# A change to a kernel

A Trainium2 kernel in Tile for eight cores. Each change is traced through the code before it is run; then its result is given, and at the end why.

## The inputs

From the reference program:

~~~python
kernel_name = 'mk_seq_preln_d1_jaxref_r8_71c02e'
~~~

The reference program's inputs, by name, type and shape, before any split over the cores:

~~~text
L0_attn_x: bfloat16 [2, 1024, 256]
L0_attn_q_kernel: bfloat16 [256, 256]
L0_attn_k_kernel: bfloat16 [256, 64]
L0_attn_v_kernel: bfloat16 [256, 64]
L0_attn_out_kernel: bfloat16 [256, 256]
L0_ffn_gate_w: bfloat16 [60, 256]
L0_ffn_shared_gate_w: bfloat16 [1, 256]
L0_ffn_w13: bfloat16 [60, 352, 256]
L0_ffn_w2: bfloat16 [60, 256, 176]
L0_ffn_se_gate_up_w: bfloat16 [1408, 256]
L0_ffn_se_down_w: bfloat16 [256, 704]
~~~

## The kernel

This version passes the check below. Parts that the changes do not touch are left out, as marked.

~~~python
import numpy as np
import ml_dtypes
import concourse.bass as bass
from concourse import mybir
BF = mybir.dt.bfloat16
F32 = mybir.dt.float32
ACTF = mybir.ActivationFunctionType
OP = mybir.AluOpType
AX = mybir.AxisListType
SP_ = 16
U_ = 3
CAP = SP_ * U_
CT = CAP // 2
JH = 4
NEG = -1.0e30
POSB = 1.0e30
def input_shard_spec():
    return {"L0_attn_x": ("core_a", None, None)}
def bc(ap, axis, n):
    a = ap.unsqueeze(axis)
    shape = list(a.shape)
    shape[axis] = n
    return a.to_broadcast(shape)
def kernel(tc, ins, outs):
# ... lines 25 to 38 left out
    with ExitStack() as es:
        cp = es.enter_context(tc.sbuf_pool(name="consts", bufs=1))
        wp = es.enter_context(tc.sbuf_pool(name="work", bufs=1))
        pp = es.enter_context(tc.sbuf_pool(name="probs", bufs=3))
        nat = es.enter_context(tc.sbuf_pool(name="nat", bufs=1))
        def sb(shape, dt, name):
            return cp.tile(shape, dt, name=name)
        def nb(shape, dt, name):
            return nat.tile(shape, dt, name=name)
        xo = sb([128, 2, 256], BF, "xo")
        xa = cp.tile([128, 8, 256], BF, name="xa", tag="sh1")
        idbt = sb([128, 128], BF, "idbt")
        uppt = sb([128, 128], BF, "uppt")
        padt = sb([1, 66], BF, "padt")
# ... lines 53 to 60 left out
        nc.scalar.dma_start(out=xo[:], in_=x_d[bass.ds((pid_a % 4) * 256, 256), :].rearrange("(p t) f -> p t f", t=2))
        nc.sync.dma_start(out=wqkv[:, :, 256:320], in_=ins["L0_attn_k_kernel"].rearrange("(c p) n -> p c n", p=128))
        nc.sync.dma_start(out=wqkv[:, :, 320:384], in_=ins["L0_attn_v_kernel"].rearrange("(c p) n -> p c n", p=128))
        nc.sync.dma_start(out=wqkv[:, :, 0:256], in_=ins["L0_attn_q_kernel"].rearrange("(c p) n -> p c n", p=128))
        nc.scalar.preload_act_table_set("natural_log_exp_and_others")
        nc.sync.dma_start(out=xa[:, 3:8, :], in_=xav[:, 3:8, :])
        pid = nc.sync.partition_id()
        q_off = (pid % 4) * 256
        nc.sync.dma_start(out=cq[:], in_=qtab_d[bass.ds(q_off, 256), :].rearrange("(p t) f -> p t f", t=2))
        nc.sync.dma_start(out=ck[:], in_=ktab_d[:, :].rearrange("(p k) f -> p k f", k=8))
        idb = idbt[:]
        dif = sb([128, 128], BF, "dif")
        avgt = sb([128, 128], BF, "avgt")
        onest = sb([128, 128], BF, "onest")
        wext = sb([128, 2, 385], BF, "wext")
        nc.gpsimd.iota(dif[:], pattern=[[1, 128]], base=0, channel_multiplier=-1, allow_small_or_imprecise_dtypes=True)
        nc.gpsimd.memset(avgt[:], 1.0 / 256)
        nc.gpsimd.memset(wext[:, :, 256:257], 1.0 / 256)
        nc.gpsimd.memset(gn[:], 0.0)
        nc.sync.dma_start(out=wo[:], in_=ins["L0_attn_out_kernel"].rearrange("(c p) n -> p c n", p=128))
        nc.sync.dma_start(out=padt[:], in_=pad_d[:, :])
        wA = nb([128, 8, 256], BF, "wA")
        wB = nb([128, 8, 256], BF, "wB")
        wC = nb([128, 8, 256], BF, "wC")
        w2n = nb([128, 8, 2, 176], BF, "w2n")
        sg = nb([128, 11, 256], BF, "sgu")
        sdn = nb([128, 2, 704], BF, "sdn")
        nc.gpsimd.memset(wC[:], 0.0)
        e0 = (pid * 15) // 2
        w13 = ins["L0_ffn_w13"]
        w2 = ins["L0_ffn_w2"]
        seg = ins["L0_ffn_se_gate_up_w"]
        nc.sync.dma_start(out=sg[:, 0:5, :], in_=seg[0:640, :].rearrange("(m p) f -> p m f", p=128))
        nc.sync.dma_start(out=sg[:, 5:10, :], in_=seg[704:1344, :].rearrange("(m p) f -> p m f", p=128))
        nc.sync.dma_start(out=sg[0:64, 10, :], in_=seg[640:704, :])
# ... lines 96 to 107 left out
        nc.sync.dma_start(out=wC[64:112], in_=w13[bass.ds(e0, 8), 304:352, :].rearrange("e p f -> p e f"))
        for dh in range(2):
            nc.sync.dma_start(out=w2n[:, :, dh, :], in_=w2[bass.ds(e0, 8), dh * 128:(dh + 1) * 128, :].rearrange("e p f -> p e f"))
        F1 = 2 * JH * CAP
        PIECES = [(0, 1, 2, 3), (4, 5), (6, 7)]
        PIECE_OF = {e: (k, n) for k, es_ in enumerate(PIECES) for n, e in enumerate(es_)}
        xs = [sb([128, 8, F1], BF, f"xs{h}") for h in range(2)]
        xr = [sb([128, 8, F1], BF, f"xr{h}") for h in range(2)]
        yr = [sb([8 * SP_, len(p_) * U_ * 256], BF, f"yr{h}") for h, p_ in enumerate(PIECES)]
        ob = [sb([128, 256], BF, f"ob{i}") for i in range(2)]
        ev = [sb([128, 8, 256], BF, f"ev{i}") for i in range(2)]
        NP = len(PIECES)
        cc = es.enter_context(tc.collective(
            replica_groups=[list(range(8))],
            shared_outs=[b[:] for b in xr + yr + ev], sems=4 + NP))
        kpad = cp.tile([128, 8, 4, 32], BF, name="kpad", tag="shd")
        qpad = sb([128, 2, 4, 4, 32], BF, "qpad")
        vaug = sb([128, 8, 4, 17], BF, "vaug")
        nc.gpsimd.memset(vaug[:, :, :, 16:17], 1.0)
        nc.gpsimd.memset(onest[:], 1.0)
        mhalf = sb([128, 1], F32, "mhalf")
        nc.gpsimd.memset(mhalf[:], -0.5)
        T13 = sb([128, 8, 2, 368], BF, "T13")
        T2a = sb([128, 8, 256], BF, "T2a")
        T2b = sb([112, 8, 256], BF, "T2b")
        SG = sb([128, 2, 11, 128], BF, "SGT")
        SD = sb([128, 6, 256], BF, "SDT")
        GT = sb([128, 2, 66], BF, "GT")
        hs = sb([128, 6, 256], BF, "hs")
        hhi = [sb([112, 8 * CAP], BF, f"hhi{b}") for b in range(2)]
        iot = sb([128, CT, 64], BF, "iot")
        nc.gpsimd.iota(iot[:], pattern=[[1, CT], [0, 64]], base=1, channel_multiplier=0, allow_small_or_imprecise_dtypes=True)
        nc.gpsimd.memset(GT[:, :, 65:66], -1.0 / 256)
        nc.gpsimd.memset(T2b[0:64], 0.0)
        nc.gpsimd.memset(SD[0:64, 5, :], 0.0)
        nc.gpsimd.memset(hs[0:64, 5, :], 0.0)
        for b in range(2):
            nc.gpsimd.memset(hhi[b][0:64], 0.0)
        PE_ACT = {mybir.EngineType.PE, mybir.EngineType.Activation}
# ... lines 147 to 152 left out
        xT = cp.tile([128, 8, 2, 128], BF, name="xT", tag="sh2")
        KT = sb([128, 8, 128], BF, "KT")
        QT = sb([128, 2, 512], BF, "QT")
        kvs = cp.tile([128, 5, 128], F32, name="kvs", tag="sh0")
        q1s = sb([128, 256], F32, "q1s")
        COL = {("q", 0): 0, ("q", 1): 4}
        for kt in range(8):
            COL[("k", kt)] = 1 + kt if kt < 3 else 2 + kt
        def sumsq(col, src):
            nc.scalar.activation(scr[:], src, ACTF.Square, accum_out=ms[:, col:col + 1])
        P0 = tc.tile_pool(name="ps0", bufs=1, space=bass.MemoryType.PSUM)
        p0 = P0.__enter__()
        tpa = p0.tile([128, 3, 2, 128], BF, name="tpa", tag="b0")
        mps = p0.tile([128, 512], F32, name="mps", tag="b1")
        tpo = p0.tile([128, 2, 2, 128], BF, name="tpo", tag="b3")
        tpc = p0.tile([128, 2, 128], BF, name="tpc", tag="b4")
        pq1 = p0.tile([128, 512], F32, name="pq1", tag="b5")
        pka = p0.tile([128, 512], F32, name="pka", tag="b6")
        pq0 = p0.tile([128, 512], F32, name="pq0", tag="b7")
        kva = pka[:, 0:387].rearrange("p (k f) -> p k f", k=3)
        def kv_mm(view, k0, n):
            for k in range(n):
                for c in range(2):
                    nc.tensor.matmul(view[:, k, :], xT[:, k0 + k, c, :], wext[:, c, 256:385],
                                     start=(k == 0 and c == 0), stop=(c == 1), skip_group_check=True)
        def q_mm(dst, i):
            for c in range(2):
                nc.tensor.matmul(dst[:, 0:257], xTo[:, i, c, :], wext[:, c, 0:257], start=(c == 0), stop=(c == 1))
        def kmean(view):
            return view[:, :, 0:1].rearrange("p k o -> p (k o)")
# ... lines 183 to 186 left out
        def bn(i, src):
            bs = wp.tile([128, 6], F32, name=f"bn{i}")
            nc.vector.bn_stats(bs[:], src)
            return bs
        def powers(lo, hi):
            nc.scalar.activation(lt[:, :, lo:hi], st[:, :, lo:hi], ACTF.Ln)
            nc.scalar.activation(rs[:, :, lo:hi], lt[:, :, lo:hi], ACTF.Exp, scale=-0.5)
        def rope_k(k0, n, view, col):
            cs = wp.tile([128, n, 32], F32, name=f"cs{k0}")
            nc.vector.tensor_tensor(cs[:], ck[:, k0:k0 + n, :], bc(rs[:, 1, col:col + n], 2, 32), OP.mult)
            v = view.rearrange("p k (h f) -> p k h f", f=16)
            r1 = wp.tile([128, n, 4, 16], F32, name=f"r1k{k0}")
            r2 = wp.tile([128, n, 4, 16], F32, name=f"r2k{k0}")
            nc.vector.tensor_tensor(r1[:], v, bc(cs[:, :, 0:16], 2, 4), OP.mult)
            nc.vector.tensor_tensor(r2[:, :, :, 0:8], v[:, :, :, 8:16], bc(cs[:, :, 16:24], 2, 4), OP.mult)
            nc.vector.tensor_tensor(r2[:, :, :, 8:16], v[:, :, :, 0:8], bc(cs[:, :, 24:32], 2, 4), OP.mult)
            nc.vector.tensor_tensor(kpad[:, k0:k0 + n, :, 0:16], r1[:], r2[:], OP.add)
        def v_scale(k0, n, view, col):
            rv = bc(rs[:, 0, col:col + n], 2, 64).rearrange("p k (h f) -> p k h f", f=16)
            nc.vector.tensor_tensor(vaug[:, k0:k0 + n, :, 0:16], view.rearrange("p k (h f) -> p k h f", f=16), rv, OP.mult)
        def rope_q(i, v):
            cs = wp.tile([128, 32], F32, name=f"csq{i}")
            nc.vector.tensor_scalar(cs[:], cq[:, i, :], rs[:, 1, COL[("q", i)]:COL[("q", i)] + 1], None, OP.mult)
            r1 = wp.tile([128, 16, 16], F32, name="q1")
            r2 = wp.tile([128, 16, 16], F32, name="q2")
            nc.vector.tensor_tensor(r1[:], v, bc(cs[:, 0:16], 1, 16), OP.mult)
            nc.vector.tensor_tensor(r2[:, :, 0:8], v[:, :, 8:16], bc(cs[:, 16:24], 1, 16), OP.mult)
            nc.vector.tensor_tensor(r2[:, :, 8:16], v[:, :, 0:8], bc(cs[:, 24:32], 1, 16), OP.mult)
            nc.vector.tensor_tensor(
                qpad[:, i, :, :, 0:16].rearrange("p g k f -> p k g f"),
                r1[:].rearrange("p (k g) f -> p k g f", k=4),
                r2[:].rearrange("p (k g) f -> p k g f", k=4), OP.add)
        def k_transpose(tk, k0, n):
            for k in range(n):
                nc.tensor.transpose(tk[:, k, :], kpad[:, k0 + k].rearrange("p k f -> p (k f)"), idb)
            nc.vector.tensor_copy(KT[:, k0:k0 + n, :], tk[:])
        def q_transpose(tq, i, eng):
            for g in range(4):
                nc.tensor.transpose(tq[:, g * 128:(g + 1) * 128], qpad[:, i, g].rearrange("p k f -> p (k f)"), idb)
            evac(eng, QT[:, i, :], tq[:])
        def evac(eng, dst, src):
            if eng is nc.scalar:
                nc.scalar.copy(dst, src)
            else:
                nc.vector.tensor_copy(dst, src)
        def late_k_stats():
            ve = st[:, 0, 5:10]
            nc.vector.tensor_tensor(m2b[:], m2b[:], m2b[:], OP.mult)
            nc.vector.tensor_scalar(ve, ms[:, 5:10], 1.0 / 256, 1e-5, OP.mult, OP.add)
            nc.vector.tensor_reduce(st[:, 1, 5:10], sqk[:, 3:8, :], AX.X, OP.add)
            nc.vector.tensor_tensor(ve, ve, m2b[:, 1:6], OP.subtract)
            nc.vector.tensor_tensor(st[:, 1, 5:10], st[:, 1, 5:10], ve, OP.add)
        def late_q_stats():
            b_ = bn(4, xo[:, 1, :])
            mv1 = wp.tile([128, 2], F32, name="mv1")
            nc.vector.bn_aggr(mv1[:], b_[:])
            nc.vector.tensor_scalar(st[:, 0, 4:5], mv1[:, 1:2], 1e-5, None, OP.add)
            nc.vector.scalar_tensor_tensor(scr[:], q1s[:], 3906.25, q1s[:], OP.mult, OP.mult)
            nc.vector.tensor_reduce(st[:, 1, 4:5], scr[:], AX.X, OP.add)
            nc.vector.tensor_tensor(st[:, 1, 4:5], st[:, 1, 4:5], st[:, 0, 4:5], OP.add)
        order = ExitStack()
        order.enter_context(tc.manual_schedule(engines=PE_ACT | {mybir.EngineType.DVE}))
        if True:
            nc.vector.memset(kpad[:], 0.0)
            nc.vector.tensor_scalar(idbt[:], dif[:], 0.0, None, OP.is_equal)
            nc.vector.memset(qpad[:], 0.0)
            nc.vector.tensor_scalar(uppt[:], dif[:], 0.0, None, OP.is_gt)
            bns = [bn(k, xa[:, k, :]) for k in range(3)]
            for kt in range(3):
                for c in range(2):
                    nc.tensor.transpose(tpa[:, kt, c, :], xa[:, kt, c * 128:(c + 1) * 128], idb)
            nc.scalar.copy(xT[:, 0:3], tpa[:])
            mpk = p0.tile([128, 128], F32, name="mpk", tag="b2")
            for c in range(2):
                nc.tensor.matmul(mpk[:], avgt[:], wqkv[:, c, 256:384], start=(c == 0), stop=(c == 1))
            b_ = bn(3, xo[:, 0, :])
            for c in range(2):
                nc.vector.tensor_tensor(wext[:, c, 257:385], wqkv[:, c, 256:384], mpk[:], OP.subtract)
            for i in range(2):
                for c in range(2):
                    nc.tensor.transpose(tpo[:, i, c, :], xo[:, i, c * 128:(c + 1) * 128], idb)
            nc.scalar.copy(xTo[:], tpo[:])
            for c in range(2):
                nc.tensor.matmul(mps[:, 0:256], avgt[:], wqkv[:, c, 0:256], start=(c == 0), stop=(c == 1))
            kv_mm(kva, 0, 3)
            for k in range(3):
# ... lines 273 to 277 left out
            nc.vector.tensor_reduce(st[:, 1, 1:4], sqk[:, 0:3, :], AX.X, OP.add)
            nc.vector.tensor_tensor(st[:, 1, 1:4], st[:, 1, 1:4], st[:, 0, 1:4], OP.add)
            q_mm(pq0, 0)
            sumsq(COL[("k", 3)], xa[:, 3, :])
            nc.scalar.activation(scr[:], pq0[:, 0:256], ACTF.Square, scale=62.5, accum_out=st[:, 1, 0:1])
            powers(1, 4)
            sumsq(COL[("k", 4)], xa[:, 4, :])
            nc.vector.bn_aggr(mvs[:, 0, :], b_[:])
            nc.vector.tensor_scalar(st[:, 0, 0:1], mvs[:, 0, 1:2], 1e-5, None, OP.add)
            nc.vector.tensor_tensor(st[:, 1, 0:1], st[:, 1, 0:1], st[:, 0, 0:1], OP.add)
            powers(0, 1)
            tpb = p0.tile([128, 4, 2, 128], BF, name="tpb", tag="b2")
            for kt in range(4):
                for c in range(2):
                    nc.tensor.transpose(tpb[:, kt, c, :], xa[:, 3 + kt, c * 128:(c + 1) * 128], idb)
            for c in range(2):
                nc.tensor.transpose(tpc[:, c, :], xa[:, 7, c * 128:(c + 1) * 128], idb)
            nc.scalar.copy(xT[:, 3:7], tpb[:])
            nc.scalar.copy(xT[:, 7], tpc[:])
            sumsq(COL[("k", 5)], xa[:, 5, :])
            rope_k(0, 3, kva[:, :, 1:65], 1)
            pkb = p0.tile([128, 512], F32, name="pkb", tag="b3")
            pkc = p0.tile([128, 512], F32, name="pkc", tag="b4")
            kvb = pkb[:, 0:387].rearrange("p (k f) -> p k f", k=3)
            kvc = pkc[:, 0:258].rearrange("p (k f) -> p k f", k=2)
            tk = p0.tile([128, 3, 128], BF, name="tk", tag="b0")
            tq = p0.tile([128, 512], BF, name="tq", tag="b1")
            for k in range(3):
                nc.tensor.transpose(tk[:, k, :], kpad[:, k].rearrange("p k f -> p (k f)"), idb)
            nc.scalar.copy(KT[:, 0:3, :], tk[:])
            sumsq(COL[("k", 6)], xa[:, 6, :])
            sumsq(COL[("k", 7)], xa[:, 7, :])
            kv_mm(kvb, 3, 3)
            nc.scalar.activation(sqk[:, 3:6, :], kvb[:, :, 1:65], ACTF.Square, scale=125.0)
            kv_mm(kvc, 6, 2)
            nc.scalar.activation(sqk[:, 6:8, :], kvc[:, :, 1:65], ACTF.Square, scale=125.0)
            rope_q(0, pq0[:, 0:256].rearrange("p (h f) -> p h f", f=16))
            nc.vector.tensor_copy(m2b[:, 1:4], kmean(kvb))
            nc.vector.tensor_copy(m2b[:, 4:6], kmean(kvc))
            q_transpose(tq, 0, nc.vector)
            q_mm(pq1, 1)
            nc.scalar.copy(kvs[:, 0:3, :], kvb[:, :, 1:129])
            nc.scalar.copy(kvs[:, 3:5, :], kvc[:, :, 1:129])
            late_k_stats()
            powers(5, 10)
            nc.scalar.copy(q1s[:], pq1[:, 0:256])
            v_scale(0, 3, kva[:, :, 65:129], 1)
        P0.__exit__(None, None, None)
        PA = tc.tile_pool(name="psA", bufs=1, space=bass.MemoryType.PSUM, reuse_waits="tile")
        ps = pm = PA.__enter__()
        MB = [2]
        sumG = sb([128, 65], F32, "sumG")
        def tr(p, off, n, src, rows=128):
            nc.tensor.transpose(p[0:n, off:off + rows], src, idb[0:rows, 0:rows])
        def job_gate():
            def ev_(p, eng):
                for c in range(2):
                    evac(eng, GT[:, c, 0:64].rearrange("p (j d) -> p d j", d=8), p[:, c * 128:c * 128 + 64].rearrange("p (d j) -> p d j", d=8))
                    evac(eng, GT[:, c, 64:65], p[:, c * 128 + 64:c * 128 + 65])
            return [lambda p, c=c: tr(p, c * 128, 128, gn[:, c * 128:(c + 1) * 128]) for c in range(2)], ev_
        def job_w13(e, c):
            cs_ = slice(c * 128, (c + 1) * 128)
            return [lambda p: tr(p, 0, 128, wA[:, e, cs_]), lambda p: tr(p, 128, 128, wB[:, e, cs_]),
                    lambda p: tr(p, 256, 128, wC[0:112, e, cs_], 112)], \
                lambda p, eng: evac(eng, T13[:, e, c, :], p[:, 0:368])
        def job_w2(e):
            def ev_(p, eng):
                evac(eng, T2a[:, e, :], p[:, 0:256])
                evac(eng, T2b[64:112, e, :], p[64:112, 256:512])
            return [lambda p, dh=dh, b=b: tr(p, b * 256 + dh * 128, 128 - 16 * b, w2n[:, e, dh, 64 * b:64 * b + 128 - 16 * b])
                    for b in range(2) for dh in range(2)], ev_
        def job_sg(m0, n):
            return [lambda p, c=c, m=m: tr(p, (c * n + m) * 128, 128, sg[:, m0 + m, c * 128:(c + 1) * 128]) for c in range(2) for m in range(n)], \
                lambda p, eng: evac(eng, SG[:, :, m0:m0 + n, :], p[:, 0:n * 256].rearrange("p (c m q) -> p c m q", c=2, m=n))
        def job_sd(m0):
            def ev_(p, eng):
                if m0 < 4:
                    evac(eng, SD[:, m0:m0 + 2, :], p[:, 0:512].rearrange("p (m q) -> p m q", m=2))
                else:
                    evac(eng, SD[:, 4, :], p[:, 0:256])
                    evac(eng, SD[64:128, 5, :], p[64:128, 256:512])
            return [lambda p, m=m, dh=dh, lo=(m0 + m) * 128 if m0 + m < 5 else 576: tr(p, m * 256 + dh * 128, 128, sdn[:, dh, lo:lo + 128])
                    for m in range(2) for dh in range(2)], ev_
        jobs = [job_gate(), job_sg(0, 2), job_sg(2, 2), job_sg(4, 2), job_sg(6, 2), job_sg(8, 2), job_sg(10, 1)]
# ... lines 362 to 366 left out
        def small_job():
            if jobs:
                t_ = pm.tile([128, 512], BF, name="tw", tag="M", bufs=MB[0])
                trs, ev_ = jobs.pop(0)
                for f in trs:
                    f(t_[:])
                ev_(t_[:], nc.vector)
        def open_batch():
            t_ = ps.tile([128, 6, 512], BF, name="tws", tag="SA")
            room.extend(t_[:, b, :] for b in range(6))
        def work(n):
            for _ in range(n):
                if jobs:
                    if not room:
                        open_batch()
                    v = room.pop(0)
                    trs, ev_ = jobs.pop(0)
                    for f in trs:
                        f(v)
                    batch.append((ev_, v))
        def flush(*engs):
            for a, (ev_, v) in enumerate(batch):
                ev_(v, engs[a % len(engs)])
            batch.clear()
            room.clear()
        x1 = sb([128, 2, 256], F32, "x1")
        xh = sb([128, 2, 256], BF, "xh")
        xhT = sb([128, 2, 256], BF, "xhT")
        D = [sb([128, CT, 64], BF, f"D{i}") for i in range(2)]
        DW = [sb([128, 8, 32, 8], BF, f"DW{i}") for i in range(2)]
        nc.gpsimd.memset(DW[0][:, :, CT:32, :], 0.0)
        nc.gpsimd.memset(DW[1][:, :, 0:32 - CT, :], 0.0)
        mask = sb([128, 2, 64], BF, "mask")
        lg = sb([128, 2, 65], F32, "lg")
        badm = sb([128, 160], BF, "badm")
        flf = sb([1, 1], F32, "flf")
        fli = sb([1, 1], mybir.dt.int32, "fli")
        posm = sb([128, 2, 64], BF, "posm")
        cw = sb([128, 2, 64], BF, "cw")
        sig = sb([128, 2], F32, "sig")
        rstd = sb([128, 2], F32, "rstd")
        nrs = sb([128, 2], F32, "nrs")
        def chain(i, O, exact=False):
            late = i == 1 and not exact
            Ov = O[:, 0:272].rearrange("p (h f) -> p h f", f=17)
            enc = wp.tile([128, 16, 16], BF, name="enc")
            rec = wp.tile([128, 16], F32, name="rec")
            nc.vector.reciprocal(rec[:], Ov[:, :, 16:17].rearrange("p h o -> p (h o)"))
            nc.vector.tensor_tensor(enc[:], Ov[:, :, 0:16], bc(rec[:], 2, 16), OP.mult)
            if not exact:
                bv = badm[:, i * 16:i * 16 + 16]
                b1 = wp.tile([128, 16], BF, name="b1")
                nc.gpsimd.tensor_scalar(b1[:], rec[:], 1e-18, None, OP.is_lt)
                nc.gpsimd.tensor_scalar(bv, rec[:], 1e18, None, OP.is_gt)
                nc.gpsimd.tensor_tensor(bv, bv, b1[:], OP.add)
            yield
            encv = enc[:].rearrange("p h f -> p (h f)")
            te = pm.tile([128, 2, 128], BF, name="te", tag="M", bufs=MB[0])
            for c in range(2):
                nc.tensor.transpose(te[:, c, :], encv[:, c * 128:(c + 1) * 128], idb)
            encT = wp.tile([128, 2, 128], BF, name="encT")
            nc.vector.tensor_copy(encT[:], te[:])
            yield
            pT = pm.tile([128, 2, 128], F32, name="pT", tag="O" if late else "M", bufs=1 if late else MB[0])
            for fc in range(2):
                nc.tensor.matmul(pT[:, fc, :], idb, xTo[:, i, fc, :], start=(fc == 0), stop=False, skip_group_check=True)
            for fc in range(2):
                for c in range(2):
                    nc.tensor.matmul(pT[:, fc, :], wo[:, c, fc * 128:(fc + 1) * 128], encT[:, c, :],
                                     start=False, stop=(c == 1), skip_group_check=True)
            hi = wp.tile([128, 2, 128], BF, name="hi")
            lo = wp.tile([128, 2, 128], BF, name="lo")
            nc.vector.tensor_copy(hi[:], pT[:])
            nc.vector.tensor_tensor(lo[:], pT[:], hi[:], OP.subtract)
            if late:
                emit_x1(i, encT)
            yield
            pg = pm.tile([128, 66], F32, name="pg", tag="O" if late else "M", bufs=1 if late else MB[0])
            nc.tensor.matmul(pg[:], onest[0:1, :], padt[:], start=True, stop=False)
            for k, t_ in enumerate((hi, lo)):
                for c in range(2):
                    nc.tensor.matmul(pg[:], t_[:, c, :], GT[:, c, :], start=False, stop=(k == 1 and c == 1))
            nc.vector.scalar_tensor_tensor(lg[:, i, :], sumG[:], pg[:, 65:66], pg[:, 0:65], OP.mult, OP.add)
            m8 = wp.tile([128, 8], F32, name="m8")
            nc.vector.max(m8[:], lg[:, i, 0:64])
            top = wp.tile([128, 1], F32, name="top")
            nc.gpsimd.tensor_copy(top[:], m8[:, 0:1])
            nc.vector.memset(m8[:, 4:8], NEG)
            rp = wp.tile([128, 64], F32, name="rp")
            nc.vector.match_replace(rp[:], m8[:], lg[:, i, 0:64], POSB)
            nc.vector.tensor_scalar(mask[:, i, :], rp[:], POSB, None, OP.is_equal)
            yield
            pos = pm.tile([128, 64], F32, name="pos", tag="M", bufs=MB[0])
            nc.tensor.matmul(pos[:], uppt[:], mask[:, i, :], start=True, stop=True)
            nc.vector.scalar_tensor_tensor(posm[:, i, :], pos[:], 1.0, mask[:, i, :], OP.add, OP.mult)
            if not exact:
                nc.gpsimd.tensor_scalar(badm[:, 32 + i * 64:96 + i * 64], posm[:, i, :], float(CT), None, OP.is_gt)
            for jh in range(2):
                sl_ = slice(jh * 32, jh * 32 + 32)
                nc.vector.tensor_tensor(D[i][:, :, sl_], iot[:, :, sl_], bc(posm[:, i, sl_], 1, CT), OP.is_equal)
            yield
            if not late:
                emit_x1(i, encT, exact)
                yield
                yield
                emit_xhT(i)
                yield
            nm = wp.tile([128, 1], F32, name="nm")
            pe = wp.tile([128, 64], F32, name="pe")
            sm = wp.tile([128, 1], F32, name="sm")
# ... lines 477 to 480 left out
            nc.vector.tensor_scalar(sig[:, i:i + 1], sig[:, i:i + 1], 1.0, None, OP.add)
            nc.vector.reciprocal(sig[:, i:i + 1], sig[:, i:i + 1])
            nc.vector.reciprocal(sm[:], sm[:])
            nc.vector.tensor_scalar(cw[:, i, :], pe[:], sm[:], None, OP.mult)
            s0 = 0 if i == 0 else 32 - CT
            nc.gpsimd.tensor_tensor(DW[i][:, :, s0:s0 + CT, :].rearrange("p j s d -> p s j d"), D[i][:].rearrange("p s (j d) -> p s j d", d=8),
                                    bc(cw[:, i, :], 1, CT).rearrange("p s (j d) -> p s j d", d=8), OP.mult)
            yield
        def gate_sums():
            q = pm.tile([128, 65], F32, name="sgp", tag="M", bufs=MB[0])
            for c in range(2):
                nc.tensor.matmul(q[:], onest[:], GT[:, c, 0:65], start=(c == 0), stop=(c == 1))
            nc.vector.tensor_copy(sumG[:], q[:])
        def emit_x1(i, encT, exact=False):
            late = i == 1 and not exact
            pj = pm.tile([128, 256], F32, name="pj", tag="M", bufs=MB[0])
            nc.tensor.matmul(pj[:], idb, xo[:, i, :], start=True, stop=False)
            for c in range(2):
                nc.tensor.matmul(pj[:], encT[:, c, :], wo[:, c, :], start=False, stop=(c == 1))
            nmr = wp.tile([128, 1], F32, name="nmr")
            if late:
                s1 = wp.tile([128, 2], F32, name="s1")
# ... lines 503 to 505 left out
                m2 = wp.tile([128, 1], F32, name="mm2")
                nc.gpsimd.tensor_tensor(m2[:], nmr[:], nmr[:], OP.mult)
                v_ = wp.tile([128, 1], F32, name="vv")
                nc.gpsimd.tensor_scalar(v_[:], s1[:, 1:2], 1.0 / 256, 1e-5, OP.mult, OP.add)
                nc.gpsimd.tensor_tensor(v_[:], v_[:], m2[:], OP.subtract)
                l_ = wp.tile([128, 1], F32, name="ll")
# ... lines 512 to 515 left out
            else:
                nc.vector.tensor_copy(x1[:, i, :], pj[:])
                bs = wp.tile([128, 6], F32, name="bs")
                nc.vector.bn_stats(bs[:], x1[:, i, :])
                mv = wp.tile([128, 2], F32, name="mv")
# ... lines 521 to 525 left out
        def emit_xhT(i):
            tx = pm.tile([128, 2, 128], BF, name="tx", tag="M", bufs=MB[0])
            for c in range(2):
                nc.tensor.transpose(tx[:, c, :], xh[:, i, c * 128:(c + 1) * 128], idb)
            nc.vector.tensor_copy(xhT[:, :, i * 128:(i + 1) * 128], tx[:])
        def dispatch_mm(part, p):
            i, jh, c, dh = part
            nc.tensor.matmul(p.rearrange("p (d j s) -> p d j s", d=4, j=JH), xh[:, i, c * 128:(c + 1) * 128],
                             D[i][:].rearrange("p s (j d) -> p d j s", d=8)[:, dh * 4:dh * 4 + 4, jh * JH:jh * JH + JH, :],
                             start=True, stop=True)
        def dispatch_ev(part, p, eng):
            i, jh, c, dh = part
            dst = xs[jh][:].rearrange("p d (c j i s) -> p d c j i s", c=2, j=JH, i=2)[:, dh * 4:dh * 4 + 4, c, :, i, :]
            evac(eng, dst, p.rearrange("p (d j s) -> p d j s", d=4, j=JH))
        def dispatch_early(part, eng=None):
            p = pm.tile([128, 4 * JH * CT], F32, name="dpe", tag="M", bufs=MB[0])
            dispatch_mm(part, p[:])
            dispatch_ev(part, p[:], eng or nc.vector)
        def dispatch_parts(todo, engs):
            p = ps.tile([128, 3, 512], F32, name="dps", tag="S")
            for b, part in enumerate(todo):
                dispatch_mm(part, p[:, b, 0:4 * JH * CT])
            for b, part in enumerate(todo):
                dispatch_ev(part, p[:, b, 0:4 * JH * CT], engs[b % len(engs)])
        units = [(i, kt, kv) for i in range(2) for kt in range(8) for kv in range(4)]
        groups = []
        while sum(map(len, groups)) < 64:
            a = sum(map(len, groups))
            groups.append(units[a:a + 3 - len(groups) % 2])
        Ot = [None, None]
        def emit_s(gi):
            g = groups[gi]
            s = ps.tile([128, 3 - gi % 2, 512], F32, name="s", tag="SB" if gi % 2 else "SA")
            for n, (i, kt, kv) in enumerate(g):
                r = slice(32 * kv, 32 * kv + 16)
                nc.tensor.matmul(s[:, n, :], KT[r, kt, :], QT[r, i, :], start=True, stop=True)
            return s
        def emit_e(g, s):
            p = pp.tile([128, 3, 512], BF, name="p")
            nc.scalar.activation(p[:, 0:len(g)], s[:, 0:len(g)], ACTF.Exp)
            return p
        def emit_pv(todo):
            for (i, kt, kv), p, n in todo:
                if Ot[i] is None:
                    Ot[i] = pm.tile([128, 512], F32, name="O", tag="O")
                for gg in range(4):
                    h = kv * 4 + gg
                    nc.tensor.matmul(Ot[i][:, h * 17:(h + 1) * 17], p[:, n, gg * 128:(gg + 1) * 128],
                                     vaug[:, kt, kv, :], start=(kt == 0 and h == 0), stop=(kt == 7),
                                     skip_group_check=True)
        if True:
            S = {0: emit_s(0), 1: emit_s(1)}
            held = []
            early = [(0, jh, c, dh) for jh in range(2) for c in range(2) for dh in range(2)]
            ch = None
            for gi, g in enumerate(groups):
                p = emit_e(g, S.pop(gi))
                if gi == 0:
                    rope_k(3, 5, kvs[:, :, 0:64], 5)
                elif gi == 5:
                    powers(4, 5)
                if gi + 2 < len(groups):
                    S[gi + 2] = emit_s(gi + 2)
                todo = held + [(u, p, n) for n, u in enumerate(g)]
                held = []
                if gi == 12:
                    held = [x_ for x_ in todo if x_[0][0] == 1]
# ... lines 593 to 597 left out
                elif gi == 1:
                    tk = pm.tile([128, 5, 128], BF, name="tk2", tag="M", bufs=MB[0])
# ... lines 600 to 606 left out
                elif gi == 8:
                    tq = pm.tile([128, 512], BF, name="tq2", tag="M", bufs=MB[0])
                    q_transpose(tq, 1, nc.vector)
                    n = 1
                elif gi == 9:
                    gate_sums()
                    n = 1
                elif gi >= 12:
                    if gi == 12:
                        ch = chain(0, Ot[0])
                    n = 0 if next(ch, "end") == "end" else 1
                    if n == 0:
                        for _ in range(2):
                            if early:
                                dispatch_early(early.pop(0))
                for _ in range(n):
                    small_job()
            ch = chain(1, Ot[1])
            next(ch)
            for _ in range(2):
                if early:
                    dispatch_early(early.pop(0), nc.scalar)
            next(ch)
            while early:
                dispatch_early(early.pop(0), nc.scalar)
            next(ch)
            work(3)
            next(ch)
            work(3)
            flush(nc.scalar)
            next(ch)
            work(6)
            for _ in ch:
                pass
            flush(nc.scalar, nc.vector)
            emit_xhT(1)
            print("jobs left", len(jobs))
        PA.__exit__(None, None, None)
        ps = es.enter_context(tc.tile_pool(name="psS", bufs=2, space=bass.MemoryType.PSUM, reuse_waits="tile"))
        pm = es.enter_context(tc.tile_pool(name="psM", bufs=1, space=bass.MemoryType.PSUM, reuse_waits="tile"))
        MB[0] = 1
        order.close()
        def send(jh):
            n = cc.remote_dma_broadcast_einops(xr[jh][:], xs[jh][:], remote_sem=cc.sems[jh], rearrange="R p S f -> S p R f")
            cc.wait_inc(cc.sems[jh], n, acquire=[xr[jh][:]])
        sh = sb([128, 2, 256], F32, "sh")
        def shared():
            for mp in range(3):
                ms_ = [m for m in (2 * mp, 2 * mp + 1) if m < 5]
                p = ps.tile([128, 2, 512], F32, name="sps", tag="S")
                for a, m in enumerate(ms_):
                    for gu in range(2):
                        for c in range(2):
                            nc.tensor.matmul(p[:, gu, a * 256:(a + 1) * 256], SG[:, c, gu * 5 + m, :], xhT[:, c, :],
                                             start=(a == 0 and c == 0), stop=(c == 1), skip_group_check=True)
                if mp == 2:
                    for c in range(2):
                        nc.tensor.matmul(p[:, 0, 256:512], SG[:, c, 10, :], xhT[:, c, :],
                                         start=False, stop=(c == 1), skip_group_check=True)
                n = len(ms_) * 256
                sl = wp.tile([128, 512], BF, name="sl")
# ... lines 668 to 672 left out
        def shared_down():
            p = pm.tile([128, 2, 256], F32, name="sd", tag="M", bufs=MB[0])
            for i in range(2):
                for m in range(6):
                    nc.tensor.matmul(p[:, i, :], hs[:, m, i * 128:(i + 1) * 128], SD[:, m, :],
                                     start=(i == 0 and m == 0), stop=(m == 5), skip_group_check=True)
            for i in range(2):
                nc.vector.scalar_tensor_tensor(sh[:, i, :], p[:, i, :], sig[:, i:i + 1], x1[:, i, :], OP.mult, OP.add)
        DT = cp.tile([128, 8, 4, 128], BF, name="DT", tag="shd")
        def combine_mats(i):
            p = ps.tile([128, 8, 2, 128], BF, name="dtp", tag="S")
            for j in range(8):
                for b in range(2):
                    nc.tensor.transpose(p[:, j, b, :], DW[i][:, j, b * SP_:(b + 1) * SP_, :].rearrange("p s d -> p (s d)"), idb)
            for h in range(2):
                evac(nc.scalar if h == 1 else nc.vector, DT[:, h * 4:h * 4 + 4, 2 * i:2 * i + 2, :], p[:, h * 4:h * 4 + 4])
        ys = [cp.tile([8 * SP_, len(p_) * U_ * 256], BF, name=f"ys{h}", tag=f"sh{h}") for h, p_ in enumerate(PIECES)]
        NR = 8 * CAP
        def gate_up(e):
            jh, jj = e // JH, e % JH
            xv = xr[jh][:].rearrange("p r (c j s) -> p c j s r", c=2, j=JH)
            p = ps.tile([128, 3, 512], F32, name="eps", tag="S")
# ... lines 695 to 698 left out
            sl = wp.tile([128, 2, NR], BF, name="esl", bufs=2)
            nc.scalar.activation(sl[:, 0, :], p[:, 0, 0:NR], ACTF.Silu)
            nc.scalar.activation(sl[64:112, 1, :], p[0:48, 2, 0:NR], ACTF.Silu)
            h = wp.tile([128, NR], BF, name="eh", bufs=2)
# ... lines 703 to 706 left out
        def down(e, h, hh):
            y0 = pm.tile([8 * SP_, 2, 256], F32, name="y0", tag="O")
            y1 = pm.tile([8 * SP_, 256], F32, name="y1", tag="M", bufs=MB[0])
            for u in range(U_):
                dst = y0[:, u, :] if u < 2 else y1[:]
                sl_ = slice(u * 8 * SP_, (u + 1) * 8 * SP_)
                nc.tensor.matmul(dst, h[:, sl_], T2a[:, e, :], start=True, stop=False)
                nc.tensor.matmul(dst, hh[:, sl_], T2b[:, e, :], start=False, stop=True)
            k, n = PIECE_OF[e]
            yv = ys[k][:].rearrange("p (j u f) -> p j u f", u=U_, f=256)
            nc.scalar.copy(yv[:, n, 0:2, :], y0[:])
            nc.vector.tensor_copy(yv[:, n, 2, :], y1[:])
            if n == len(PIECES[k]) - 1:
# ... lines 720 to 722 left out
        def combine(ks, pc, i):
            todo = [(k, n, e, b) for k in ks for n, e in enumerate(PIECES[k]) for b in range(2)]
            for x_, (k, n, e, b) in enumerate(todo):
                yv = yr[k][:].rearrange("p (j u f) -> p j u f", u=U_, f=256)
                nc.tensor.matmul(pc, DT[:, e, 2 * i + b, :], yv[:, n, i + b, :], start=(x_ == 0), stop=(x_ == len(todo) - 1))
        def make_flag():
            q = pm.tile([1, 160], F32, name="flp", tag="M", bufs=MB[0])
            nc.tensor.matmul(q[:], onest[:, 0:1], badm[:], start=True, stop=True)
            nc.vector.tensor_reduce(flf[:], q[:], AX.X, OP.max)
            nc.vector.tensor_copy(fli[:], flf[:])
        def fallback():
            for i in range(2):
                Of = pm.tile([128, 512], F32, name="Of", tag="O")
                for h in range(16):
                    kv, g = h // 4, h % 4
                    r = slice(32 * kv, 32 * kv + 16)
                    s = ps.tile([128, 2, 512], F32, name="fs", tag="S")
                    for b in range(2):
                        nc.tensor.matmul(s[:, b, :], QT[r, i, g * 128:(g + 1) * 128],
                                         KT[r, b * 4:b * 4 + 4, :].rearrange("p k f -> p (k f)"), start=True, stop=True)
                    mx = wp.tile([128, 1], F32, name="fmx")
                    nc.vector.tensor_reduce(mx[:], s[:].rearrange("p b f -> p (b f)"), AX.X, OP.max)
                    nc.vector.tensor_scalar(mx[:], mx[:], -1.0, None, OP.mult)
                    p = pp.tile([128, 3, 512], BF, name="p")
                    nc.scalar.activation(p[:, 0:2, :], s[:], ACTF.Exp, bias=mx[:])
                    pt = pm.tile([128, 8, 128], BF, name="fpt", tag="M", bufs=MB[0])
                    for k in range(8):
                        nc.tensor.transpose(pt[:, k, :], p[:, k // 4, (k % 4) * 128:(k % 4 + 1) * 128], idb)
                    q = pp.tile([128, 3, 512], BF, name="p")
                    nc.vector.tensor_copy(q[:, 0:2, :].rearrange("p b f -> p (b f)"), pt[:].rearrange("p k f -> p (k f)"))
                    for k in range(8):
                        nc.tensor.matmul(Of[:, h * 17:(h + 1) * 17], q[:, k // 4, (k % 4) * 128:(k % 4 + 1) * 128], vaug[:, k, kv, :],
                                         start=(h == 0 and k == 0), stop=(k == 7), skip_group_check=True)
                for _ in chain(i, Of, exact=True):
                    pass
            shared()
            shared_down()
            cwf = wp.tile([128, 2, 64], F32, name="cwf")
            nc.vector.tensor_tensor(cwf[:], cw[:], mask[:], OP.mult)
            for d in range(8):
                for j in range(d % 2, 8):
                    e = (d * 15) // 2 + j
                    nat_ = pp.tile([128, 3, 512], BF, name="p")
                    nv = nat_[:].rearrange("p b f -> p (b f)")
                    for b, n in enumerate((128, 128, 96)):
                        nc.sync.dma_start(out=nv[0:n, b * 256:(b + 1) * 256], in_=w13[e, b * 128:b * 128 + n, :])
                    for dh in range(2):
                        nc.sync.dma_start(out=nv[:, 768 + dh * 176:944 + dh * 176], in_=w2[e, dh * 128:(dh + 1) * 128, :])
                    tr_ = pp.tile([128, 3, 512], BF, name="p")
                    tv = tr_[:].rearrange("p b f -> p (b f)")
                    for c in range(2):
                        t_ = pm.tile([128, 512], BF, name="ftw", tag="M", bufs=MB[0])
# ... lines 775 to 777 left out
                    t_ = pm.tile([128, 512], BF, name="ftw", tag="M", bufs=MB[0])
# ... lines 779 to 783 left out
                    gu = ps.tile([128, 2, 2, 256], F32, name="fgu", tag="S")
                    for b, n in enumerate((128, 48)):
                        for a in range(2):
                            for c in range(2):
                                lo = c * 352 + a * 176 + b * 128
                                nc.tensor.matmul(gu[0:n, b, a, :], tv[:, lo:lo + n], xhT[:, c, :],
                                                 start=(a == 0 and c == 0), stop=(c == 1), skip_group_check=True)
                    hb = pp.tile([128, 3, 512], BF, name="p")
                    for b, n in enumerate((128, 48)):
                        nc.scalar.activation(hb[0:n, 2, 0:256], gu[0:n, b, 0, :], ACTF.Silu)
                        nc.vector.tensor_tensor(hb[0:n, b, 0:256], hb[0:n, 2, 0:256], gu[0:n, b, 1, :], OP.mult)
                    y = pm.tile([128, 2, 256], F32, name="fy", tag="O")
                    for i in range(2):
                        for b, n in enumerate((128, 48)):
                            nc.tensor.matmul(y[:, i, :], hb[0:n, b, i * 128:(i + 1) * 128], tv[0:n, 704 + b * 256:960 + b * 256],
                                             start=(i == 0 and b == 0), stop=(b == 1), skip_group_check=True)
                    for i in range(2):
                        nc.vector.scalar_tensor_tensor(sh[:, i, :], y[:, i, :], cwf[:, i, j * 8 + d:j * 8 + d + 1], sh[:, i, :], OP.mult, OP.add)
        with tc.manual_schedule(engines=PE_ACT):
# ... lines 803 to 809 left out
            while jobs:
                t_ = ps.tile([128, 6, 512], BF, name="tws", tag="S")
# ... lines 812 to 825 left out
            for i in range(2):
                pc = ps.tile([128, 256], F32, name="pc", tag="S")
                combine([0, 1], pc[:], i)
                nc.vector.tensor_tensor(sh[:, i, :], pc[:], sh[:, i, :], OP.add)
            outv = out_d.rearrange("b (r p t) f -> t p (b r) f", r=4, p=128)
        with tc.If(bad > 0, preferred_fallthrough_block=False, label="exact"):
            with tc.manual_schedule(engines=PE_ACT | {mybir.EngineType.DVE}):
                fallback()
# ... lines 834 to 836 left out
        with tc.manual_schedule(engines=PE_ACT):
            for i in range(2):
                pc = ps.tile([128, 256], F32, name="pcl", tag="S")
# ... lines 840 to 845 left out
~~~

## The check

Each version is built for the chip and then run in the instruction-level simulator with its race detector on. The run must end, and the outputs must be finite and agree with the reference within bounds. A version can fail by a data race, a semaphore race, a deadlock, NaN or inf, wrong values, a read of memory that it has not written, or a refusal by the build. The simulator fills memory that was never written with NaN and refuses most reads of bytes that still belong to an earlier tile. Tile gives a tile its slot at its first write; tiles of one tag take their slots in the order in which the code first writes them, while other ready work may be reordered; a deadlock over slots is found when the kernel is built. The race detector takes semaphore waits and drains, with what follows from them, as order. Queue order serves between TensorE's matmuls and transposes, except in the row-tile case below; on another engine it does not order a compute instruction's write after an earlier compute instruction's read, whatever the distance. It also counts as data races, when nothing orders them, two engines on one PSUM bank and 32-partition quadrant, reads included; two matmuls from different row tiles of one tiling mode into one bank and quadrant; and two Pool instructions in which different Q7 cores both read or both write the same 16 partitions, the cores being counted from each operand's start partition. A wait on an engine's compute instruction covers its earlier compute instructions. Most reads of SBUF or PSUM bytes last written under another tensor's name are refused, padding included.

## Change 1, to the kernel above

~~~diff
--- before.py
+++ after.py
@@ -75,6 +75,8 @@
         wext = sb([128, 2, 385], BF, "wext")
         nc.gpsimd.iota(dif[:], pattern=[[1, 128]], base=0, channel_multiplier=-1, allow_small_or_imprecise_dtypes=True)
         nc.gpsimd.memset(avgt[:], 1.0 / 256)
+        wrm = sb([128, 512], BF, "wrm")
+        nc.gpsimd.memset(wrm[:], 0.0)
         nc.gpsimd.memset(wext[:, :, 256:257], 1.0 / 256)
         nc.gpsimd.memset(gn[:], 0.0)
         nc.sync.dma_start(out=wo[:], in_=ins["L0_attn_out_kernel"].rearrange("(c p) n -> p c n", p=128))
@@ -122,8 +124,9 @@
             shared_outs=[b[:] for b in xr + yr + ev], sems=4 + NP))
         kpad = cp.tile([128, 8, 4, 32], BF, name="kpad", tag="shd")
         qpad = sb([128, 2, 4, 4, 32], BF, "qpad")
-        vaug = sb([128, 8, 4, 17], BF, "vaug")
-        nc.gpsimd.memset(vaug[:, :, :, 16:17], 1.0)
+        vaug = sb([128, 8, 4, 32], BF, "vaug")
+        nc.gpsimd.memset(vaug[:], 1.0)
+        idf = sb([128, 128], F32, "idf")
         nc.gpsimd.memset(onest[:], 1.0)
         mhalf = sb([128, 1], F32, "mhalf")
         nc.gpsimd.memset(mhalf[:], -0.5)
@@ -244,13 +247,19 @@
             nc.vector.scalar_tensor_tensor(scr[:], q1s[:], 3906.25, q1s[:], OP.mult, OP.mult)
             nc.vector.tensor_reduce(st[:, 1, 4:5], scr[:], AX.X, OP.add)
             nc.vector.tensor_tensor(st[:, 1, 4:5], st[:, 1, 4:5], st[:, 0, 4:5], OP.add)
+        wps = p0.tile([128, 512], F32, name="wps", tag="b7")
+        def warm(n):
+            for _ in range(n):
+                nc.tensor.matmul(wps[:], avgt[:], wrm[:], start=True, stop=True)
         order = ExitStack()
         order.enter_context(tc.manual_schedule(engines=PE_ACT | {mybir.EngineType.DVE}))
         if True:
             nc.vector.memset(kpad[:], 0.0)
             nc.vector.tensor_scalar(idbt[:], dif[:], 0.0, None, OP.is_equal)
             nc.vector.memset(qpad[:], 0.0)
+            nc.vector.tensor_copy(idf[:], idbt[:])
             nc.vector.tensor_scalar(uppt[:], dif[:], 0.0, None, OP.is_gt)
+            warm(4)
             bns = [bn(k, xa[:, k, :]) for k in range(3)]
             for kt in range(3):
                 for c in range(2):
@@ -292,6 +301,7 @@
                     nc.tensor.transpose(tpb[:, kt, c, :], xa[:, 3 + kt, c * 128:(c + 1) * 128], idb)
             for c in range(2):
                 nc.tensor.transpose(tpc[:, c, :], xa[:, 7, c * 128:(c + 1) * 128], idb)
+            warm(3)
             nc.scalar.copy(xT[:, 3:7], tpb[:])
             nc.scalar.copy(xT[:, 7], tpc[:])
             sumsq(COL[("k", 5)], xa[:, 5, :])
@@ -316,6 +326,7 @@
             nc.vector.tensor_copy(m2b[:, 4:6], kmean(kvc))
             q_transpose(tq, 0, nc.vector)
             q_mm(pq1, 1)
+            warm(1)
             nc.scalar.copy(kvs[:, 0:3, :], kvb[:, :, 1:129])
             nc.scalar.copy(kvs[:, 3:5, :], kvc[:, :, 1:129])
             late_k_stats()
@@ -408,11 +419,25 @@
         nrs = sb([128, 2], F32, "nrs")
         def chain(i, O, exact=False):
             late = i == 1 and not exact
-            Ov = O[:, 0:272].rearrange("p (h f) -> p h f", f=17)
+            if exact:
+                Ov = O[:, 0:272].rearrange("p (k g f) -> p k g f", k=4, g=4)
+            else:
+                ots = wp.tile([128, 512], F32, name="ots")
+                if late:
+                    nc.scalar.copy(ots[:, 0:256], O[:, 0:256])
+                    nc.vector.tensor_copy(ots[:, 256:512], O[:, 256:512])
+                else:
+                    nc.vector.tensor_copy(ots[:], O[:])
+                yield
+                o2 = pm.tile([128, 4, 128], F32, name="o2", tag="M", bufs=MB[0])
+                for g in range(4):
+                    nc.tensor.transpose(o2[:, g, :], ots[:, g * 128:(g + 1) * 128], idf[:])
+                Ov = o2[:].rearrange("p g (k f) -> p k g f", f=32)
             enc = wp.tile([128, 16, 16], BF, name="enc")
             rec = wp.tile([128, 16], F32, name="rec")
-            nc.vector.reciprocal(rec[:], Ov[:, :, 16:17].rearrange("p h o -> p (h o)"))
-            nc.vector.tensor_tensor(enc[:], Ov[:, :, 0:16], bc(rec[:], 2, 16), OP.mult)
+            recv = rec[:].rearrange("p (k g) -> p k g", k=4)
+            nc.vector.reciprocal(recv, Ov[:, :, :, 16:17].rearrange("p k g o -> p k (g o)"))
+            nc.vector.tensor_tensor(enc[:].rearrange("p (k g) f -> p k g f", k=4), Ov[:, :, :, 0:16], bc(recv, 3, 16), OP.mult)
             if not exact:
                 bv = badm[:, i * 16:i * 16 + 16]
                 b1 = wp.tile([128, 16], BF, name="b1")
@@ -568,11 +593,8 @@
             for (i, kt, kv), p, n in todo:
                 if Ot[i] is None:
                     Ot[i] = pm.tile([128, 512], F32, name="O", tag="O")
-                for gg in range(4):
-                    h = kv * 4 + gg
-                    nc.tensor.matmul(Ot[i][:, h * 17:(h + 1) * 17], p[:, n, gg * 128:(gg + 1) * 128],
-                                     vaug[:, kt, kv, :], start=(kt == 0 and h == 0), stop=(kt == 7),
-                                     skip_group_check=True)
+                nc.tensor.matmul(Ot[i][32 * kv:32 * kv + 32, :], vaug[:, kt, kv, :], p[:, n, :], start=(kt == 0), stop=(kt == 7),
+                                 skip_group_check=True)
         if True:
             S = {0: emit_s(0), 1: emit_s(1)}
             held = []
@@ -622,6 +644,7 @@
                 for _ in range(n):
                     small_job()
             ch = chain(1, Ot[1])
+            next(ch)
             next(ch)
             for _ in range(2):
                 if early:
@@ -751,7 +774,7 @@
                     q = pp.tile([128, 3, 512], BF, name="p")
                     nc.vector.tensor_copy(q[:, 0:2, :].rearrange("p b f -> p (b f)"), pt[:].rearrange("p k f -> p (k f)"))
                     for k in range(8):
-                        nc.tensor.matmul(Of[:, h * 17:(h + 1) * 17], q[:, k // 4, (k % 4) * 128:(k % 4 + 1) * 128], vaug[:, k, kv, :],
+                        nc.tensor.matmul(Of[:, h * 17:(h + 1) * 17], q[:, k // 4, (k % 4) * 128:(k % 4 + 1) * 128], vaug[:, k, kv, 0:17],
                                          start=(h == 0 and k == 0), stop=(k == 7), skip_group_check=True)
                 for _ in chain(i, Of, exact=True):
                     pass
~~~

### Trace

1. The hunks in order.
 - `wrm` [128,512] BF, zeroed on Pool.
 - `vaug` widens from 17 to 32 columns and is all ones at first; `idf` [128,128] F32 is new.
 - `wps` [128,512] F32 is taken from `p0` with `tag="b7"`; `warm(n)` writes it.
 - `tensor_copy(idf, idbt)` and `warm(4)` come before the first transposes.
 - `warm(3)` comes after the `tpb`/`tpc` transposes.
 - `warm(1)` comes after `q_mm(pq1, 1)`.
 - `chain` gains `ots` (SBUF), `o2` (PSUM tag "M"), an extra yield, and new views of `Ov` and `rec`.
 - `emit_pv` becomes one matmul per unit, into partitions 32kv to 32kv+31 of `Ot[i]`.
 - One more `next(ch)` for `chain(1)`.
 - `fallback` slices `vaug` to 0:17.

2. `wrm` and `avgt`. Is either read before it is written? Pool runs `memset(avgt[:], 1.0 / 256)` and `memset(wrm[:], 0.0)`; the matmul reads both under the same names, so Tile places the wait. The operands are legal: 128 stationary columns, 512 moving, bf16, one 2 KiB bank of fp32 output.

3. `vaug`. `nc.gpsimd.memset(vaug[:], 1.0)` covers all 32 columns; `v_scale` overwrites 0:16 later. Columns 17 to 31 stay 1.0, so the extra output rows are finite sums. Pool's memset and the DVE writes overlap in bytes, so Tile orders them.

4. `idf` is written on DVE from `idbt`, itself written two DVE instructions earlier. This is a same-engine read after write, which the Trainium skill says queue order alone does not make safe; the tile dependency on `idbt` supplies the wait. The name `idf` is written before `o2` reads it.

5. `wps` and tag b7. Pool `p0` has `bufs=1`, and b7 already belongs to `pq0 = p0.tile([128, 512], F32, name="pq0", tag="b7")`. Which is written first? In code order PE issues:
 - `warm(4)`: four writes of `wps`;
 - the `tpa` transposes, `mpk`, `tpo`, `mps`, `kv_mm(kva, 0, 3)`;
 - `q_mm(pq0, 0)`: first write of `pq0`;
 - the `tpb`/`tpc` transposes, then `warm(3)`: `wps` again;
 - the `tk` transposes, `kv_mm(kvb, 3, 3)`, `kv_mm(kvc, 6, 2)`, the `tq` transposes, `q_mm(pq1, 1)`, then `warm(1)`: last access of `wps`.
 A slot is given at the first write, so `wps` takes the only b7 slot at `warm(4)`, although `pq0` was declared earlier.

6. Can `pq0` get the slot at `q_mm(pq0, 0)`? The release of `wps` depends on all its accessors, and one `wps` object is made outside `warm`, so those are all 4 + 3 + 1 = 8 matmuls. The eighth stands after `q_mm(pq1, 1)`. So `q_mm(pq0, 0)` needs a release that cannot come before `warm(1)`.

7. Could the scheduler move `warm(3)` and `warm(1)` ahead of `q_mm(pq0, 0)`? They depend only on `avgt` and `wrm`, so the data would allow it. But `order.enter_context(tc.manual_schedule(engines=PE_ACT | {mybir.EngineType.DVE}))` is entered just before the section and closed only after P0 exits, so PE keeps the written order. PE thus reaches `q_mm(pq0, 0)`, waits for the `wps` release, and the matmuls that would allow it are queued behind it on the same engine. That is a cycle.

8. Would the reverse slot order break the cycle? If `pq0` came first, its last reader is `rope_q(0, pq0[:, 0:256]...)` on DVE, after `q_mm(pq0, 0)` on PE; `warm(4)`, ahead of it on PE, would then wait for `pq0`'s release. That too is a cycle. Nor does another slot exist: tags b0 to b7 at one 2 KiB bank each fill all eight banks. The older shared tags differ: `mps` and `tq` on b1, or `tpo` and `pkb` on b3, are used one wholly after the other.

9. `emit_pv`. Output partitions 32kv lie in quadrant kv, with M = 32 and K = 128: four column tiles, one row tile. `start=(kt == 0)` is set once per quadrant; the Trainium skill limits the bits cleared by a starting matmul to the bank × quadrants written, so kv = 1 does not erase kv = 0. The units run kv fastest, so kt=0, kv=0..3 start the four quadrants and kt=7 ends them. Values hold.

10. `chain`. Row 32k+f, column g*128+q of O becomes `o2[q, g, 32k+f]`; the view `"p g (k f) -> p k g f"` with f=32 gives head k*4+g, as `h = kv * 4 + gg` did. Column 16 is the sum of ones, the denominator. `ots`, `idf` and `o2` are all F32. `o2` is 4×128×4 = 2048 bytes, one bank. In the late case ACT and DVE read the O bank both; Tile serialises two engines on one bank within a tensor.

11. Yields of `chain(0)`: ten by the printed lines, where there were nine. The groups are 13 threes and 12 twos covering 63 units, plus one of 1: 26 groups, so gi 12 to 25 gives 14 calls. Ten yield; four end and dispatch two parts each, 8 of the 8 early parts. The extra `next(ch)` realigns `chain(1)`. The `Ot[0]` read comes in the first `next` at gi 12, and i = 1 units are held there, so tag "O" does not cross itself on the printed lines.

12. `fallback`: `vaug[:, k, kv, 0:17]` matches h*17 strides, and the exact view with f=17 over 272 columns agrees.

13. SBUF growth is 1024 (`wrm`) + 960 (`vaug`) + 512 (`idf`) + 2048 (`ots`) = 4544 bytes per partition. The total cannot be formed, since declarations are left out (also parts of `chain`, `emit_x1` and `fallback`).

14. Weighing. Steps 9 to 12 find no value or ordering fault. Steps 5 to 8 find two interleaved lifetimes in the one-buffer tag b7 with PE order fixed, a cycle on every schedule. It is met while slots are assigned at build, before any simulation. The forecast is a slot deadlock between `wps` and `pq0`.

Verdict before the run: it deadlocks (chance of passing: 4 in 100).

### Result

The version deadlocked.

~~~text
concourse.bass_interp.DeadlockException: Deadlock detected!
Tile pq0_227 (needed by I-286, InstMatmult from kernel.py::183) is waiting for a slot of tag 'b7' of pool 'ps0' (bufs=1); all of that tag's slots are held by wps_232.
If the tiles on a line above must be live at the same time, raise bufs= for their tag or give some of them another tag.
Core 0, ins I-287, InstMatmult from kernel.py::183 deadlocked waiting for instruction I-286, InstMatmult from kernel.py::183 to start in instruction I-287
Core 0, ins I-289, InstActivation from kernel.py::291 deadlocked waiting for instruction I-287, InstMatmult from kernel.py::183 to complete in instruction I-289
Core 0, ins I-290, InstActivation from kernel.py::195 deadlocked waiting for instruction I-289, InstActivation from kernel.py::291 to start in instruction I-290
Core 0, ins I-291, InstActivation from kernel.py::196 deadlocked waiting for instruction I-290, InstActivation from kernel.py::195 to complete in instruction I-291
Core 0, ins I-292, InstActivation from kernel.py::165 deadlocked waiting for instruction I-289, InstActivation from kernel.py::291 to complete in instruction I-292
Core 0, ins I-292, InstActivation from kernel.py::165 deadlocked waiting for instruction I-291, InstActivation from kernel.py::196 to start in instruction I-292
Core 0, ins I-295, InstTensorTensor from kernel.py::296 deadlocked waiting for instruction I-289, InstActivation from kernel.py::291 to complete in instruction I-295
Core 0, ins I-296, InstActivation from kernel.py::195 deadlocked waiting for instruction I-295, InstTensorTensor from kernel.py::296 to complete in instruction I-296
Core 0, ins I-296, InstActivation from kernel.py::195 deadlocked waiting for instruction I-292, InstActivation from kernel.py::165 to start in instruction I-296
Core 0, ins I-297, InstActivation from kernel.py::196 deadlocked waiting for instruction I-
~~~

## Trying a fix

Steps 5 to 8 found this: `pq0_227`, needed by I-286 in `q_mm`, waits for the sole `b7` slot, held by `wps_232`. A repair can use a separate `wps` per `warm` call. On `b0`, `tpa` and `tk` are each read between calls, without blocking `pq0`.

~~~diff
--- before.py
+++ after.py
@@ -248,6 +248,6 @@
             nc.vector.tensor_reduce(st[:, 1, 4:5], scr[:], AX.X, OP.add)
             nc.vector.tensor_tensor(st[:, 1, 4:5], st[:, 1, 4:5], st[:, 0, 4:5], OP.add)
-        wps = p0.tile([128, 512], F32, name="wps", tag="b7")
         def warm(n):
+            wps = p0.tile([128, 512], F32, name="wps", tag="b0")
             for _ in range(n):
                 nc.tensor.matmul(wps[:], avgt[:], wrm[:], start=True, stop=True)
~~~

The `b0` order becomes four warm matmuls, `tpa`, three, `tk`, one. The ACT copies out of `tpa` and `tk` stand before the next warm call, and neither needs a later PE instruction, so no cycle remains and eight banks suffice. The risks are the 4544 bytes of SBUF growth from step 13 and a fault in the new attention path that the build deadlock hid. Both look small beside the closed cycle. Chance of passing: 84 in 100.

The patched version passed the check.

The run confirms that no slot deadlock is left and that the rest of change 1 passes; the patched version was not run on a chip. The patch cures the fault and keeps all eight warm matmuls. It gives up some freedom: `warm(1)` now waits for the ACT copy out of `tk`. The last call could instead have used `b2`, whose `tpb` is copied out earlier; that variant was not run.

## Why change 1 failed

The deciding rule is Tile's: a slot is given at the first write and comes free only after the last access of the tile. In a one-buffer tag under a fixed engine order, no use of one tile may therefore stand behind the next tile's first write on the same engine, and none on another engine may depend on that write. Before the change, `pq0` was the only tile of its tag in `ps0` on the printed lines, so nothing there competed for that slot.

On a chip. The build stops while the instructions are being ordered, so no program exists and nothing reaches a chip.

The trace in hindsight. The forecast was right. Steps 5 to 7 decided it, and they hold.

The counts of step 11 hold as well. Group sizes go 3, 2, 3, 2 and so on, since `3 - len(groups) % 2` uses the number of groups; 13 threes and 12 twos make 39 + 24 = 63, and the 26th group takes the one unit left, which gives 26 groups. The printed non-exact path of `chain(0)` had nine yields (five through `D`, three from `emit_x1` to `emit_xhT`, one last), so it has ten now, leaving four of the 14 calls to dispatch the eight early parts. Left-out lines could add yields; early parts left over would then go to `dispatch_early(early.pop(0), nc.scalar)`. The patched version leaves these lines as they were, and it passed.

To carry over. In short: when a new tile shares a one-buffer tag in a section whose engine order is fixed, check that no use of the tile written first stands behind the next tile's first write on that engine, or waits for that write from another engine; a scratch tile reused at several later points holds the slot throughout.
